# A change to a kernel

A Trainium2 kernel in raw Bass. Each change is traced through the code before it is run; then its result is given, and at the end why.

## The inputs

From the reference program:

~~~python
kernel_name = 'mk_gnn_preln_d4_gnn_r32_9aa2c1'
~~~

The reference program's inputs, by name, type and shape:

~~~text
x: float32 [3125, 256]
src: int32 [50000]
dst: int32 [50000]
edge_attr_5: float32 [50000, 5]
edge_weight: float32 [50000]
L0_gnn_edge_rep: float32 [6250, 256]
L0_gnn_W1: float32 [512, 256]
L0_gnn_g1: float32 [256]
L0_gnn_b1: float32 [256]
L0_gnn_W2a: float32 [256, 512]
L0_gnn_g2a: float32 [512]
L0_gnn_b2a: float32 [512]
L0_gnn_W2b: float32 [512, 256]
L0_gnn_g2b: float32 [256]
L0_gnn_b2b: float32 [256]
L0_gnn_epsilon: float32 []
L1_gnn_lin0_w: float32 [256, 256]
L1_gnn_lin0_b: float32 [256]
L1_gnn_conv_w: float32 [3, 256, 256]
L2_gnn_weight: float32 [256, 256]
L2_gnn_attn_l: float32 [4, 64]
L2_gnn_attn_r: float32 [4, 64]
L3_gnn_W1: float32 [256, 256]
L3_gnn_b1: float32 [256]
L3_gnn_W2: float32 [256, 256]
L3_gnn_b2: float32 [256]
L3_gnn_wa1: float32 [256]
L3_gnn_ba1: float32 [1]
L3_gnn_wa2: float32 [256]
L3_gnn_ba2: float32 [1]
~~~

## The kernel

This version passes the check below. Parts that the changes do not touch are left out, as marked.

~~~python
from contextlib import ExitStack
import concourse.bass as bass
from concourse import mybir
ALU = mybir.AluOpType
ACT = mybir.ActivationFunctionType
F32 = mybir.dt.float32
F32R = mybir.dt.float32r
BF16 = mybir.dt.bfloat16
F16 = mybir.dt.float16
U8 = mybir.dt.uint8
I32 = mybir.dt.int32
AX_X = mybir.AxisListType.X
P = 128
# ... lines 14 to 16 left out
NT = -(-N // P)
NP = NT * P
# ... lines 19 to 22 left out
JH = H // P
# ... lines 24 to 34 left out
assert GRP * NG == NCH and NBAT * 8 == NCH and NPASS * 8 == KS and (NCH * P + NT * (P - 1)) // P <= KS
# ... lines 36 to 38 left out
HEADS = 4
OC = H // HEADS
XW = H + 2 * HEADS
XE = H + HEADS
GROUPS = ((0, 4), (4, 3))
UW = 2 * BLK
RING = 6
# ... lines 46 to 52 left out
assert (NT - 1) % OUTT == 0
LG = 5
AHEAD = 1
DRAIN_AT = 3
NSPLIT = NT // LG
# ... lines 58 to 64 left out
assert len(TESTED) == GRP - SORT_G
# ... lines 66 to 71 left out
MID_W = -(-FIRST_W // NG) * NG + sum(W_MID[k % len(W_MID)] for k in range(LEFT_C))
PAIR_0 = -(-MID_W // (2 * NG))
PAIRS = GRP // 2 - PAIR_0
assert MID_W == PAIR_0 * 2 * NG and GRP % 2 == 0
class Signal:
    def __init__(self, sem):
        self.sem, self.n, self.extra = sem, 0, 0
    def on(self, ins, by=1):
        ins.then_inc(self.sem, by)
        self.n += by
        return self.n + self.extra
def wait(eng, sem, value):
    if isinstance(value, int) and value <= 0:
        return
    eng.wait_ge(sem, value)
def unit_blocks(gi, h):
    b0, nb = GROUPS[gi]
    return range(b0 + 2 * h, min(b0 + nb, b0 + 2 * h + 2))
def unit_keys(gi, h):
    return [(GROUPS[gi][0], j, b) for j in range(JH) for b in unit_blocks(gi, h)]
def group_keys(gi):
    return unit_keys(gi, 0) + unit_keys(gi, 1)
def rows_step(q):
    ts = range(q * LG, (q + 1) * LG)
    order = [(ts[0], "gx")]
# ... lines 97 to 104 stand in the diff
    dense = [key for gi in range(len(GROUPS)) for key in group_keys(gi)]
    plan = []
    def add(stage, keys, who):
        plan.extend((stage, k, who) for k in keys)
    add("ix", [(0,), (1,), (2,)], "V")
    add("base", [(0,)], "V")
    add("erT", tg, "A")
    add("Q", pairs, "A")
    add("hT", tg, "A")
    add("P", pairs, "A")
    add("mean", [(0,), (1,)], "V")
    add("agg0", dense, "V")
    add("h2", [(j, b) for j in range(2 * JH) for b in range(NB)], "A")
    add("h3", [(j, b) for j in range(JH) for b in range(NB)], "A")
    add("back0", pairs, "V")
    add("gT1", tg, "A")
    add("x0", [(j, b) for j in range(JH) for b in range(NB)], "A")
    add("x0n", pairs, "V")
    add("dinv", [(g,) for g in range(-(-NT // 4))], "V")
    for li in range(3):
        add(f"agg1{li}", dense, "V")
# ... lines 126 to 135 stand in the diff
    add("agg3", dense, "V")
    add("back3", pairs, "V")
    return plan
def gnn_kernel(nc, x, src, dst, edge_weight, edge_rep, W1, g1, b1, W2a, g2a, b2a, W2b, g2b, b2b,
               epsilon, lin0_w, lin0_b, conv_w, gat_w, attn_l, attn_r, aW1, ab1, aW2, ab2,
               wa1, ba1, wa2, ba2, out):
    plan = psum_plan()
    number = {(s, k): g for g, (s, k, _) in enumerate(plan)}
    nth, seen = [], {"A": 0, "V": 0}
    for _, _, who in plan:
        seen[who] += 1
        nth.append(seen[who])
    bank_of, prev_of, held = [], [], {}
    for g, (s, _, _) in enumerate(plan):
        k = FRONT_BANKS[g % len(FRONT_BANKS)] if s in FRONT else (g - number["agg0", plan[number["mean", (1,)] + 1][1]]) % 8
        bank_of.append(k)
        prev_of.append(held.get(k))
        held[k] = g
    with ExitStack() as ctx:
        def sb(name, shape, dt=F32):
            return ctx.enter_context(nc.sbuf_tensor(name, shape, dt))
        def sem(name):
            return ctx.enter_context(nc.semaphore(name))
        ctx.enter_context(nc.allow_non_contiguous_dma(reason="channel vectors onto partitions"))
        counts = nc.dram_tensor("counts", (SPARE + NG * P, 1), F32).ap()
# ... lines 161 to 166 left out
        tab_l = nc.dram_tensor("tab_l", (NP, HEADS), F32).ap()
# ... lines 168 to 186 left out
        RA, RB, RC, RD, RE, RF = (k * W_ for k in range(6))
        x_nat = view(RA, NT, H)
        g_nat = view(RB, NT, H)
        gT = view(RC, JH, NP)
# ... lines 191 to 199 left out
        assert PAY2 + 16 * NT <= RING * UW and NCH <= 16 * NT <= BLK
        cells_b = (ring_t[:, R_AT:R_AT + NG * P], view(6 * W_ - NG * P, NG * P))
        cross = [typed(f"cross{k}", reg_at + 4 * (4 * W_ + k * NG * NG * P // 2), NG * NG * P, BF16) for k in range(2)]
        assert NG * NG * P <= W_
# ... lines 204 to 208 left out
        assert 4 * 3 * NCH + 2 * NCH <= 2 * LW
# ... lines 210 to 227 left out
        assert at <= F0 + W_
        tmp_s = [view(at + k * KS, KS) for k in range(2)]; at += 2 * KS
        low_sb = typed("low_sb", reg_at + 4 * at, 4 * P, BF16); at += 2 * P
        assert at <= F0 + 11264
# ... lines 232 to 235 left out
        assert (ZS + SQ) * 2 * H <= 24 * H
# ... lines 237 to 244 left out
        assert at + 5 * P <= 6 * W_ - NG * P
# ... lines 246 to 253 left out
        assert DR + ROWS * UW <= W_ and LD + 2 * UW <= W_ and (ROWS + 2) * UW <= W_
        supT, x0T, dinv_row = view(RD, JH, NP), view(RE, JH, NP), view(RF, DR)
        gT2 = view(RF, JH, NP)
        x_edge, lg_nat, xt_edge = view(RD, NT, H), view(RD + NT * H, NT, HEADS), view(RD + NT * XW, NT, XE)
# ... lines 258 to 264 left out
        wts = sb("wts", [P, 8 * H + 2 * XW + 6 * H + 6 * H])
# ... lines 266 to 270 left out
        gatw = weight(10 * H, JH, XW)
        w31 = weight(10 * H + 2 * XW, JH, H)
        w32 = weight(12 * H + 2 * XW, JH, H)
        CONV = 14 * H + 2 * XW
# ... lines 275 to 287 left out
        assert 10 * NCH <= CONV
# ... lines 289 to 318 left out
        el = sb("el", [P, NT, HEADS])
        al = sb("al", [P, NT, HEADS])
# ... lines 321 to 328 left out
        assert NG * P + P == 2 * 512
# ... lines 330 to 335 left out
        filled, drained_v, drained_a = names("filled", "drained_v", "drained_a")
        drained = {"V": drained_v, "A": drained_a}
        ln_var, ln_std, ln_scale, ln_out = names("ln_var", "ln_std", "ln_scale", "ln_out")
# ... lines 339 to 368 left out
        edge_l = [sem(f"edge_l{s}") for s in range(NSPLIT)]
        edge_x = [sem(f"edge_x{s}") for s in range(NSPLIT)]
# ... lines 371 to 374 left out
        def nat(d, rows=NP):
# ... lines 376 to 384 left out
        def empty_bank(eng, g, also=()):
            eng.wait_ge(filled, g + 1)
            return ps[bank_of[g]]
        def tiles_of(key, per):
            return range(key[-1] * per, min(NT, key[-1] * per + per))
# ... lines 390 to 396 left out
        def wait_unit_used(eng, q):
            pi, gi, t, h = unit(q)
            if t == NT - 1:
                eng.wait_ge(filled, number[passes[pi], unit_keys(gi, h)[-1]] + 1)
# ... lines 401 to 410 left out
        def lhs_step(pi, s):
            return {0: 0, 2: NSPLIT, 3: NSPLIT + NPAIR, 4: NSPLIT + 2 * NPAIR}[pi] + s + 1
        def high_rows(q):
# ... lines 414 to 422 left out
            if pi in (0, 4):
                nc.scalar.activation(high, ring[q % RING][:, 0:w], ACT.Copy).then_inc(rows_high, 1)
# ... lines 425 to 427 left out
        def low_rows(q):
            pi, _, t, _ = unit(q)
            w = unit_width(q)
            rows, high, low = ring[q % RING][:, 0:w], rows_split(pi, q)[:, 0:w].bitcast(F32), low_part(q)[:, 0:w]
            both = pi == 0 and q < GU and q % 2 == 0
            nc.vector.wait_ge(rows_high, q + 2 if both else q + 1)
            if pi in (0, 4):
                nc.vector.tensor_tensor(low, rows, high, ALU.subtract).then_inc(rows_low, 1)
            else:
                nc.vector.scalar_tensor_tensor(low, rows, dinv[:, t:t + 1], high, ALU.mult,
# ... lines 438 to 447 left out
        def _(sp):
# ... lines 449 to 462 left out
            for rows, flat, zeroed, n in ((counts_rows, counts, zeroed_c, NG), (weights_rows, weights, zeroed_w, 2 * NG)):
                for t in range(NT):
                    sp.dma_start(rows[t * P:(t + 1) * P].rearrange("r (a b) -> r a b", a=NB), wide).then_inc(zeroed, 16)
# ... lines 466 to 510 left out
            def load_unit(q):
                pi, gi, t, h = unit(q)
                rows = counts_rows if pi in (0, 4) else weights_rows
# ... lines 514 to 516 left out
                sp.dma_start(ring[q % RING][:, 0:unit_width(q)],
                             rows[t * P:(t + 1) * P, c0:c0 + unit_width(q)]).then_inc(ring_full[q % RING], 16)
# ... lines 519 to 525 left out
                load_pair(i)
            sp.wait_ge(pair_ready, PAIRS)
            sp.wait_ge(cells_ready, GRP)
            sp.wait_ge(zeroed_c, 16 * (NT + 1))
            sp.wait_ge(zeroed_w, 16 * (NT + 1))
            sp.wait_ge(count_added, 16 * NE)
            for q in range(RING):
                load_unit(q)
            sp.dma_start(w2a, W2a.rearrange("(j p) n -> p j n", p=P)).then_inc(w_loaded, 16)
            sp.dma_start(w2b, W2b.rearrange("(j p) n -> p j n", p=P)).then_inc(w_loaded, 16)
            sp.dma_start(lin0, lin0_w.rearrange("(j p) n -> p j n", p=P)).then_inc(w_loaded, 16)
            sp.dma_start(gatw[:, :, 0:H], gat_w.rearrange("(j p) n -> p j n", p=P)).then_inc(w_loaded, 16)
            sp.dma_start(w31, aW1.rearrange("(j p) n -> p j n", p=P)).then_inc(w_loaded, 16)
            sp.dma_start(w32, aW2.rearrange("(j p) n -> p j n", p=P)).then_inc(w_loaded, 16)
            for (name, n), v in zip(VECS, (g2a, b2a, g2b, b2b, lin0_b, ab1, wa1)):
                o = V0[name]
                sp.dma_start(vec[:, o:o + n], v.rearrange("(j p) -> p j", p=P)).then_inc(w_loaded, 16)
            sp.dma_start(epsc[:, 1:2], ba1.unsqueeze(0).to_broadcast([P, 1])).then_inc(w_loaded, 16)
            sp.dma_start(epsc[:, 2:3], ba2.unsqueeze(0).to_broadcast([P, 1])).then_inc(w_loaded, 16)
            for pi in range(4):
                stream(pi)
                if pi == 0:
                    sp.wait_ge(filled, number["Q", (12,)] + 1)
                    sp.dma_start(attn[:, 0, :], attn_l.rearrange("h d -> (h d)").unsqueeze(0).to_broadcast([P, H])).then_inc(gat_loaded, 16)
                    sp.dma_start(attn[:, 1, :], attn_r.rearrange("h d -> (h d)").unsqueeze(0).to_broadcast([P, H])).then_inc(gat_loaded, 16)
            for s in range(NSPLIT):
                sp.wait_ge(ln_out, 2 * NT + (s + 1) * LG)
                sp.dma_start(tab_x[s * LG * P:(s + 1) * LG * P].rearrange("(t p) c -> p t c", p=P),
                             g_nat[:, s * LG:(s + 1) * LG, :]).then_inc(xt_stored, 16)
            sp.wait_ge(drained_a, nth[number["lg", (0,)]])
            sp.dma_start(tab_l.rearrange("(t p) c -> p t c", p=P), lg_nat).then_inc(l_stored, 16)
            sp.wait_ge(filled, number["h3", (JH - 1, NB - 1)] + 1)
            sp.dma_start(ab2row, ab2.unsqueeze(0).to_broadcast([P, H])).then_inc(gat_loaded, 16)
            sp.dma_start(wa2row, wa2.unsqueeze(0).to_broadcast([P, H])).then_inc(gat_loaded, 16)
            stream(4)
            for k, t0 in enumerate(range(0, NT - 1, OUTT)):
                sp.wait_ge(drained_v, nth[number["back3", ((t0 + OUTT - 1) // 2,)]])
                sp.dma_start(out[t0 * P:(t0 + OUTT) * P].rearrange("(t p) c -> p t c", p=P),
                             x_nat[:, t0:t0 + OUTT, :]).then_inc(stored, 16)
            sp.wait_ge(drained_v, nth[number["back3", (NPAIR - 1,)]])
            sp.dma_start(out[(NT - 1) * P:(NT - 1) * P + 48], x_nat[0:48, NT - 1, :]).then_inc(stored, 16)
            sp.dma_start(out[(NT - 1) * P + 48:N], x_nat[48:LAST, NT - 1, :]).then_inc(stored, 16)
            sp.wait_ge(stored, 16 * ((NT - 1) // OUTT + 2))
        @block.gpsimd
        def _(pool):
            pool.memset(ident[:, :], 0.0).then_inc(consts_ready, 1)
            pool.memset(ones[:, :], 1.0).then_inc(consts_ready, 1)
            pool.wait_ge(consts_ready, 2)
            pool.affine_select(out=ident[:, :], in_=ident[:, :], compare_op=ALU.not_equal, fill=1.0,
                               base=0, pattern=[[-1, P]], channel_multiplier=1).then_inc(consts_ready, 1)
            pool.iota(cols[:, :], [[1, P]], base=0, channel_multiplier=0, allow_small_or_imprecise_dtypes=True).then_inc(consts_ready, 1)
            pool.affine_select(out=prior[:, :], in_=ones[:, :], compare_op=ALU.is_gt, fill=0.0,
                               base=0, pattern=[[-1, P]], channel_multiplier=1).then_inc(consts_ready, 1)
            pool.affine_select(out=after_p[:, :], in_=ones[:, :], compare_op=ALU.is_gt, fill=0.0,
                               base=0, pattern=[[1, P]], channel_multiplier=-1).then_inc(consts_ready, 1)
            pool.iota(steps[:, :], [[1, KS]], base=0, channel_multiplier=0, allow_small_or_imprecise_dtypes=True).then_inc(consts_ready, 1)
            pool.iota(my_row, [[0, 1]], base=0, channel_multiplier=1, allow_small_or_imprecise_dtypes=True).then_inc(consts_ready, 1)
            pool.iota(spare, [[P, NG]], base=SPARE, channel_multiplier=1, allow_small_or_imprecise_dtypes=True).then_inc(consts_ready, 1)
            pool.iota(k_col, [[P, 4]], base=0, channel_multiplier=1, allow_small_or_imprecise_dtypes=True).then_inc(consts_ready, 1)
# ... lines 585 to 636 left out
                add_weights(W_MID[k % len(W_MID)])
            assert done_w == MID_W
            add_weights(NE)
            pool.memset(i_src[:, :], N).then_inc(gi_cleared, 1)
            pool.memset(i_dst[:, :], N).then_inc(gi_cleared, 1)
            pool.wait_ge(gi_cleared, 2)
            full = (NT - 1) * P
            for ix, dram in ((i_src, src), (i_dst, dst)):
                pool.dma_start(ix[:, 0:NT - 1], dram[0:full].rearrange("(t p) -> p t", p=P)).then_inc(gi_ready, 16)
                pool.dma_start(ix[0:LAST, NT - 1:NT], dram[full:N].unsqueeze(1)).then_inc(gi_ready, 16)
            pool.wait_ge(gi_ready, 64)
            pool.wait_ge(xt_stored, 16 * NSPLIT)
            for s in range(NSPLIT + 1):
                for t in range(s * LG, (s + 1) * LG) if s < NSPLIT else ():
                    pool.indirect_dma_start(x_edge[:, t, :], None, tab_x,
                                            bass.IndirectOffsetOnAxis(ap=i_dst[:, t:t + 1], axis=0)).then_inc(edge_x[s], 16)
                if s == 1:
                    pool.wait_ge(l_stored, 16)
                for t in range((s - 1) * LG, s * LG) if s else ():
                    pool.indirect_dma_start(el[:, t, :], None, tab_l,
                                            bass.IndirectOffsetOnAxis(ap=i_src[:, t:t + 1], axis=0)).then_inc(edge_l[s - 1], 16)
            pool.wait_ge(ln_out, 4 * NT)
            pool.tensor_tensor(x_nat, x_nat, g_nat, ALU.add).then_inc(x_plus, 1)
        @block.scalar
        def _(act):
# ... lines 662 to 668 stand in the diff
                        act.activation(g_nat[:, t, :], x_nat[:, t, :], ACT.Relu, bias=sc[:, 3, t:t + 1],
                                       scale=sc[:, 2, t:t + 1]).then_inc(ln_out, 1)
                    if stage:
                        copy_groups(q * LG // 4)
                copied = [0]
                def copy_groups(upto):
                    for g in range(copied[0], upto):
                        ts = tiles_of((g,), 4)
                        for j in range(JH):
                            bank = empty_bank(act, number[stage, (j, g)])
                            emptied(act.activation(dest[:, j, ts[0] * P:(ts[-1] + 1) * P], bank[:, 0:len(ts) * P], ACT.Copy))
                    copied[0] = upto
                if stage == "hT":
                    act.wait_ge(drained_v, 3)
                before(0)
                for q in range(NT // LG):
                    act.wait_ge(ln_var, k * (NT // LG) + q + 1)
                    ts = slice(q * LG, (q + 1) * LG)
                    act.activation(sc[:, 1, ts], sc[:, 0, ts], ACT.Sqrt).then_inc(ln_std, 1)
                    if q + 1 < NT // LG:
# ... lines 689 to 694 stand in the diff
            def copy_rows(q):
                for t, stage in rows_step(q):
                    bank = empty_bank(act, number[stage, (t,)])
                    if stage == "gx":
                        emptied(act.activation(edge_T[t % 2], bank[:, 0:H], ACT.Copy))
                    else:
                        emptied(act.activation(xt_edge[:, t, :], bank[:, 0:XE], ACT.Copy))
            def copy_pairs(stage, dest):
                for g in range(-(-NT // 2)):
                    q = number[stage, (g,)]
                    bank = empty_bank(act, q)
                    ts = tiles_of((g,), 2)
                    emptied(act.activation(dest[:, ts[0]:ts[-1] + 1, :],
                                           bank[:, 0:len(ts) * H].rearrange("p (t c) -> p t c", c=H), ACT.Copy))
            def load_rows(dst_t, dram, s):
                act.dma_start(dst_t[:, 0:NT - 1, :], nat(dram)).then_inc(s, 16)
                act.dma_start(dst_t[0:48, NT - 1, :], dram[(NT - 1) * P:(NT - 1) * P + 48]).then_inc(s, 16)
                act.dma_start(dst_t[48:LAST, NT - 1, :], dram[(NT - 1) * P + 48:N]).then_inc(s, 16)
            act.wait_ge(memset_done, 1)
            load_rows(x_nat, x, x_loaded)
            act.wait_ge(cells_ready_cp, 1)
            act.dma_start(cells[0:3 * P].rearrange("(b p) e -> p b e", p=P), cell_cp[:, 0:3, :]).then_inc(cells_stored, 16)
            act.dma_start(cells[3 * P:NCH], cell_cp[0:NCH - 3 * P, 3, :]).then_inc(cells_stored, 16)
            def load_cells(g):
                wait(act, same_ready, cells_free(g))
                k, _ = cells_slot(g)
                act.dma_start(cells_b[k], cells[g * NG:(g + 1) * NG].rearrange("a e -> (a e)").unsqueeze(0).to_broadcast([P, NG * P])).then_inc(r_loaded[k], 16)
            load_rows(er_nat, edge_rep[0:N], er_loaded)
            act.wait_ge(cells_stored, 32)
            load_cells(0)
            for g in range(-(-NT // 4)):
                ts = tiles_of((g,), 4)
                for j in range(JH):
                    bank = empty_bank(act, number["erT", (j, g)])
                    emptied(act.activation(erT[:, j, ts[0] * P:(ts[-1] + 1) * P], bank[:, 0:len(ts) * P], ACT.Copy))
            load_cells(1)
            copy_pairs("Q", q_nat)
            layernorm(0, stage="hT", dest=gT)
            load_cells(2)
            copy_pairs("P", g_nat)
# ... lines 735 to 737 left out
            act.dma_start(nat(tab_p), g_nat[:, 0:NT - 1, :]).then_inc(tables_stored, 16)
            act.dma_start(tab_p[(NT - 1) * P:(NT - 1) * P + 48], g_nat[0:48, NT - 1, :]).then_inc(tables_stored, 16)
            act.dma_start(tab_p[(NT - 1) * P + 48:N], g_nat[48:LAST, NT - 1, :]).then_inc(tables_stored, 16)
            load_cells(4)
            for i in range(NBAT):
                act.wait_ge(unit_ready, i + 1)
                for c in range(8 * i, 8 * i + 8):
                    wait(act, sorted_n, c - 7)
                    h, u = hot_l[c % 8], unit_hot[i % 2][:, c % 8 * P:(c % 8 + 1) * P]
                    act.activation(h[:, 0:P], u, ACT.Copy, scale=pay1[:, c:c + 1])
                    act.activation(h[:, P:2 * P], u, ACT.Copy, scale=pay2[:, c:c + 1]).then_inc(lanes_ready, 1)
                if i % 3 == 0:
                    load_cells(EARLY + i // 3 + 2)
                if i == 30:
                    act.wait_ge(centred, 2)
                    act.wait_ge(tables_stored, 16 * 4)
                    act.activation(lhs_r[RB][:, :], q_nat, ACT.Copy).then_inc(q_high_ready, 1)
# ... lines 755 to 768 left out
            act.activation(gT[:, :, :], gT[:, :, :], ACT.Identity, scale=epsc[:, 3:4]).then_inc(gT_scaled, 1)
            def high_lhs(pi, s, dest, got):
                act.wait_ge(lhs_in, lhs_step(pi, s))
                act.activation(dest, got, ACT.Copy).then_inc(lhs_high, 1)
# ... lines 773 to 779 left out
            for q in range(PU):
                if q % ROWS == 0 and q // ROWS < NSPLIT:
                    high_step(0, q // ROWS)
                high_rows(q)
            for stage, dest, nj in (("h2", h2T, 2 * JH), ("h3", h3T, JH)):
                if stage == "h3":
                    act.wait_ge(filled, number["h2", (2 * JH - 1, NB - 1)] + 1)
                for j in range(nj):
                    for b in range(NB):
                        bank = empty_bank(act, number[stage, (j, b)])
                        emptied(act.activation(dest[:, j, b * BLK:(b + 1) * BLK], bank[:, 0:BLK], ACT.Copy))
                    r = j if stage == "h2" else 2 * JH + j
                    act.wait_ge(bnn_var, r + 1)
                    act.activation(sc[:, 1, j:j + 1], sc[:, 0, j:j + 1], ACT.Sqrt).then_inc(bnn_std, 1)
                    act.wait_ge(bnn_scale, r + 1)
                    for b in range(NB):
                        act.activation(dest[:, j, b * BLK:(b + 1) * BLK], dest[:, j, b * BLK:(b + 1) * BLK], ACT.Relu,
                                       bias=sc[:, 3, j:j + 1], scale=sc[:, 2, j:j + 1]).then_inc(bnn_relu, 1)
            layernorm(1, stage="gT1", dest=gT)
            act.wait_ge(w_loaded, 16 * LOADS)
            act.wait_ge(bnn_relu, 3 * JH * NB)
            act.wait_ge(filled, number["h3", (JH - 1, NB - 1)] + 1)
            for j in range(JH):
                for b in range(NB):
                    bank = empty_bank(act, number["x0", (j, b)])
                    emptied(act.activation(x0T[:, j, b * BLK:(b + 1) * BLK], bank[:, 0:BLK], ACT.Relu,
                                           bias=vec[:, V0["lin0_b"] + j:V0["lin0_b"] + j + 1]))
            for q in range(PU, PU + ROWS):
                high_rows(q)
            for li in range(3):
                for gi in range(NPAIR) if li else ():
                    ts = slice(2 * gi, min(NT, 2 * gi + 2))
                    high_lhs(1 + li, gi, lhs_split(1, 0)[:, ts, :], out_pair[gi % 2][:, 0:ts.stop - ts.start, :])
                high_pass(1 + li, ROWS)
                if li < 2:
                    for q in range((2 + li) * PU, (2 + li) * PU + ROWS):
                        high_rows(q)
# ... lines 817 to 828 stand in the diff
            for j in range(JH):
                for b in range(NB):
                    bank = empty_bank(act, number["xi", (j, b)])
                    emptied(act.activation(xiT[:, j, b * BLK:(b + 1) * BLK], bank[:, 0:BLK], ACT.Identity,
                                           bias=vec[:, V0["ab1"] + j:V0["ab1"] + j + 1]))
            for b in range(NB):
                bank = empty_bank(act, number["a1", (b,)])
                emptied(act.activation(a1row[:, b * BLK:(b + 1) * BLK], bank[:, 0:BLK], ACT.Identity,
                                       bias=epsc[:, 1:2]))
            act.wait_ge(drained_a, nth[number["a1", (NB - 1,)]])
            def sigmoid(u):
                if u >= ROWS:
                    act.wait_ge(att_mul, u - ROWS + 1)
                _, gi, t, h = unit(u)
                if gi == 0 and h == 0 and t % LG == 0:
                    act.wait_ge(xj_ready, t // LG + 1)
                c0 = unit_blocks(gi, h)[0] * BLK
                act.activation(att[u % ROWS][:, 0:unit_width(u)], a1row[:, c0:c0 + unit_width(u)], ACT.Sigmoid,
                               bias=a2[:, t:t + 1]).then_inc(att_sig, 1)
            for u in range(AHEAD):
                sigmoid(u)
            for u in range(PU):
                if u + AHEAD < PU:
                    sigmoid(u + AHEAD)
                high_rows(4 * PU + u)
        @block.tensor
        def _(pe):
            def open_bank(g):
                if prev_of[g] is not None:
                    pe.wait_ge(drained[plan[prev_of[g]][2]], nth[prev_of[g]])
                return ps[bank_of[g]]
            def to_T(stage, src_nat, done, base, groups=range(-(-NT // 4))):
                for gi in groups:
                    for j in range(JH):
                        bank = open_bank(number[stage, (j, gi)])
                        ts = tiles_of((gi,), 4)
                        for t in ts:
                            if done is not None:
                                pe.wait_ge(done, base + t + 1)
                            m = pe.transpose(bank[:, (t - ts[0]) * P:(t - ts[0] + 1) * P],
                                             src_nat[:, t, j * P:(j + 1) * P], ident[:, :])
                        m.then_inc(filled, 1)
            def node_rows(stage, lhs, rhs, width=H, per=2, nk=JH, base=0, block_ready=None):
                for gi in range(-(-NT // per)):
                    bank = open_bank(number[stage, (gi,)])
                    ts = tiles_of((gi,), per)
# ... lines 875 to 881 left out
                    m.then_inc(filled, 1)
            def wait_block(name, b):
                for b0, nb in GROUPS:
                    if b0 <= b < b0 + nb:
                        pe.wait_ge(drained_v, nth[number[name, (b0, JH - 1, b)]])
            def node_cols(stage, w, rhs, nj, nk, relu_ready=None, block_ready=None):
                for j in range(nj):
                    for b in range(NB):
                        bank = open_bank(number[stage, (j, b)])
# ... lines 891 to 897 left out
                        m.then_inc(filled, 1)
            def back(stage, src_T, block_ready=None, tail=None, relu_ready=None):
                for gi in range(-(-NT // 2)):
                    bank = open_bank(number[stage, (gi,)])
                    ts = tiles_of((gi,), 2)
# ... lines 903 to 912 left out
                    m.then_inc(filled, 1)
            def dense(pi):
                name = passes[pi]
                for q in range(pi * PU, (pi + 1) * PU):
                    _, gi, t, h = unit(q)
                    blocks = unit_blocks(gi, h)
                    if gi == 0 and h == 0:
                        if pi == 1:
                            pe.wait_ge(drained_v, nth[number["x0n", (t // 2,)]])
# ... lines 922 to 925 left out
                    for j in range(JH):
                        lhs = [lhs_split(pi, part)[:, t, j * P:(j + 1) * P] for part in range(2)]
                        for part, rows in ((0, high), (0, low), (1, high)):
                            for b in blocks:
                                g = number[name, (GROUPS[gi][0], j, b)]
                                first = t == 0 and part == 0 and rows is high
                                last = t == NT - 1 and part == 1
                                bank = open_bank(g) if first else ps[bank_of[g]]
                                c = (b - blocks[0]) * BLK
                                m = pe.matmul(bank[:, 0:BLK], lhs[part], rows[:, c:c + BLK], start=first, stop=last)
                                if last:
                                    m.then_inc(filled, 1)
# ... lines 938 to 950 left out
            for f, (flat, ready) in enumerate(((f_dst, (raw_cvt, 1)), (f_src, (raw_cvt, 2)), (raw_w, (raw_ready, 16 * 9)))):
                bank = open_bank(number["ix", (f,)])
# ... lines 953 to 955 left out
                m.then_inc(filled, 1)
            bank = open_bank(number["base", (0,)])
            pe.wait_ge(totals_ready, NT)
            pe.matmul(bank[:, 0:NT], after_p[:, :], tot[:, :], start=True, stop=True)
            pe.matmul(bank[:, 32:32 + NT], ones[:, :], tot[:, :], start=True, stop=True).then_inc(filled, 1)
            group_totals(0)
            pe.wait_ge(er_loaded, 48)
            to_T("erT", er_nat, None, 0)
            pe.wait_ge(w1_signed, 1)
            pe.wait_ge(drained_a, nth[number["erT", (JH - 1, 6)]])
            node_rows("Q", erT, w1, base=JH)
            to_T("hT", g_nat, ln_out, 0)
            pe.wait_ge(drained_a, nth[number["hT", (JH - 1, 6)]])
            node_rows("P", gT, w1)
            group_totals(1)
            for k, nat_t in enumerate((g_nat, q_nat)):
                bank = open_bank(number["mean", (k,)])
                pe.wait_ge(drained_a, nth[number["P" if k == 0 else "Q", (NPAIR - 1,)]])
                for t in range(NT):
                    m = pe.matmul(bank[:, 0:H], ones[:, :], nat_t[:, t, :], start=(t == 0), stop=(t == NT - 1))
                m.then_inc(filled, 1)
            group_totals(2)
            pe.wait_ge(drained_v, nth[number["mean", (1,)]])
# ... lines 979 to 1060 left out
                                      skip_group_check=True)
                m.then_inc(pair_tot, 1)
            for i in range(PAIRS):
                pair_totals(i)
            dense(0)
            pe.wait_ge(w_loaded, 16 * LOADS)
            node_cols("h2", w2a, uT, 2 * JH, JH, block_ready="agg0")
            node_cols("h3", w2b, h2T, JH, 2 * JH, relu_ready=(2 * JH - 1) * NB)
            back("back0", h3T, tail=tail0, relu_ready=(3 * JH - 1) * NB)
            to_T("gT1", g_nat, ln_out, NT)
            pe.wait_ge(drained_a, nth[number["gT1", (JH - 1, 6)]])
            node_cols("x0", lin0, gT, JH, JH)
            pe.wait_ge(drained_a, nth[number["x0", (JH - 1, NB - 1)]])
            pe.wait_ge(sup_tail, 1)
            back("x0n", x0T)
            for gi in range(-(-NT // 4)):
                bank = open_bank(number["dinv", (gi,)])
                ts = tiles_of((gi,), 4)
                for t in ts:
                    m = pe.matmul(bank[:, (t - ts[0]) * P:(t - ts[0] + 1) * P],
                                  dinv[:, t:t + 1].to_broadcast([P, P]), ident[:, :], start=True, stop=True)
                m.then_inc(filled, 1)
            for li in range(3):
                dense(1 + li)
                if li == 0:
# ... lines 1086 to 1098 stand in the diff
                for t, stage in rows_step(q):
                    bank = open_bank(number[stage, (t,)])
                    if stage == "xt":
                        pe.wait_ge(drained_a, nth[number["gx", (t,)]])
                    for k in range(JH):
                        if stage == "gx":
                            m = pe.transpose(bank[:, k * P:(k + 1) * P], x_edge[:, t, k * P:(k + 1) * P], ident[:, :])
                        else:
# ... lines 1107 to 1116 stand in the diff
            for b in range(NB):
                bank = open_bank(number["a1", (b,)])
                for k in range(JH):
                    pe.wait_ge(xi_ready, k * NB + b + 1)
                    m = pe.matmul(bank[:, 0:BLK], vec[:, V0["wa1"] + k:V0["wa1"] + k + 1].to_broadcast([P, P]),
                                  xiT[:, k, b * BLK:(b + 1) * BLK], start=(k == 0), stop=(k == JH - 1))
                m.then_inc(filled, 1)
            dense(4)
            back("back3", outT, block_ready="agg3", tail=out_t)
        @block.vector
        def _(v):
            step = Signal(ctx.enter_context(nc.semaphore("dve_step")))
            loop_signals = [step]
            def do(ins):
                v.wait_ge(step.sem, step.on(ins))
            def emptied(ins):
                ins.then_inc(drained_v, 1)
            def after(g):
                v.wait_ge(drained_v, nth[g])
            def layernorm(k, ready=lambda q: None):
                def scales(q):
                    ts = slice(q * LG, (q + 1) * LG)
                    v.wait_ge(ln_std, k * (NT // LG) + q + 1)
                    do(v.reciprocal(sc[:, 2, ts], sc[:, 1, ts]))
                    v.scalar_tensor_tensor(sc[:, 3, ts], mv[:, ts, 0], -1.0, sc[:, 2, ts], ALU.mult, ALU.mult).then_inc(ln_scale, 1)
                for q in range(NT // LG):
                    ready(q)
                    ts = slice(q * LG, (q + 1) * LG)
                    for t in range(q * LG, (q + 1) * LG):
                        last = v.bn_stats(stats[:, t, :], x_nat[:, t, :])
                    do(last)
                    for t in range(q * LG, (q + 1) * LG):
                        last = v.bn_aggr(mv[:, t, :], stats[:, t, :])
                    do(last)
                    v.tensor_scalar(sc[:, 0, ts], mv[:, ts, 1], BN_EPS, None, ALU.add).then_inc(ln_var, 1)
                    if q:
                        scales(q - 1)
                scales(NT // LG - 1)
            def pair_bank(stage, gi):
                bank = empty_bank(v, number[stage, (gi,)])
                ts = tiles_of((gi,), 2)
# ... lines 1158 to 1160 left out
            def add_pairs(stage, pairs):
                for gi in pairs:
                    ts, got = pair_bank(stage, gi)
                    emptied(v.tensor_tensor(x_nat[:, ts, :], x_nat[:, ts, :], got, ALU.add))
                after(number[stage, (pairs[-1],)])
# ... lines 1166 to 1178 left out
            d_bank = empty_bank(v, number["ix", (0,)])
            i_hi, t_dst = scan[0].bitcast(I32), scan[1]
            emptied(v.tensor_copy(t_dst, d_bank[:, 0:NCH]))
# ... lines 1182 to 1188 left out
            s_bank = empty_bank(v, number["ix", (1,)])
            do(v.scalar_tensor_tensor(t_cell, t_dst, float(LD), s_bank[:, 0:NCH], ALU.mult, ALU.add))
            do(v.scalar_tensor_tensor(t_wc, s_bank[:, 0:NCH], float(LD), t_dst, ALU.mult, ALU.add))
            emptied(v.tensor_scalar(i_hi, s_bank[:, 0:NCH], float(PAT), None, ALU.add))
# ... lines 1193 to 1200 left out
            w_bank = empty_bank(v, number["ix", (2,)])
            emptied(v.tensor_copy(t_w, w_bank[:, 0:NCH]))
# ... lines 1203 to 1250 left out
            bank = empty_bank(v, number["base", (0,)])
# ... lines 1252 to 1257 left out
            emptied(v.scalar_tensor_tensor(at_0, first, float(P), bank[:, 0:NT], ALU.mult, ALU.add))
# ... lines 1259 to 1265 left out
            layernorm(0)
# ... lines 1267 to 1279 left out
            v.wait_ge(filled, number["erT", (JH - 1, 6)] + 1)
# ... lines 1281 to 1285 left out
            def centre(k, nat_t):
                bank = empty_bank(v, number["mean", (k,)])
# ... lines 1288 to 1298 left out
            for k, nat_t in enumerate((g_nat, q_nat)):
# ... lines 1300 to 1467 left out
            def drain_agg0(gi):
                for key in group_keys(gi):
                    bank = empty_bank(v, number["agg0", key])
                    _, j, b = key
                    bs = slice(b * BLK, (b + 1) * BLK)
                    emptied(v.scalar_tensor_tensor(uT[:, j, bs], bank[:, 0:BLK], neg_a[:, j:j + 1], gT[:, j, bs],
                                                   ALU.mult, ALU.add))
            for s in range(NSPLIT):
# ... lines 1476 to 1481 left out
            low_pass(0, NSPLIT * ROWS, drain_agg0)
            v.wait_ge(gat_loaded, 32)
            for k, (side, j) in enumerate((side, j) for side in range(2) for j in range(JH)):
                do(v.tensor_tensor(attn_tmp[:, 0, :], gatw[:, j, 0:H], attn[:, side, :], ALU.mult))
                v.tensor_reduce(gatw[:, j, XW - (side + 1) * HEADS:XW - side * HEADS],
                                attn_tmp[:, 0, :].rearrange("p (h d) -> p h d", h=HEADS), AX_X, ALU.add).then_inc(gat_w_ready, 1)
                v.wait_ge(gat_w_ready, k + 1)
            for r, (stage, src_T, nj, gam, bet) in enumerate((("h2", h2T, 2 * JH, "g2a", "b2a"), ("h3", h3T, JH, "g2b", "b2b"))):
                for j in range(nj):
                    for b in range(NB):
                        v.wait_ge(drained_a, nth[number[stage, (j, b)]])
# ... lines 1493 to 1502 left out
            layernorm(1, lambda q: add_pairs("back0", step_pairs(q)))
            v.wait_ge(filled, number["h3", (JH - 1, NB - 1)] + 1)
            v.memset(x0T[:, :, LD:NP], 0.0)
            v.memset(supT[:, :, LD:NP], 0.0).then_inc(sup_tail, 1)
            v.wait_ge(filled, number["x0", (JH - 1, NB - 1)] + 1)
            for gi in range(NPAIR):
                ts, got = pair_bank("x0n", gi)
                do(v.tensor_copy(lhs_split(1, 0)[:, ts, :], got))
                emptied(v.tensor_tensor(lhs_split(1, 1)[:, ts, :], got, lhs_split(1, 0)[:, ts, :].bitcast(F32),
                                        ALU.subtract))
            for gi in range(-(-NT // 4)):
                bank = empty_bank(v, number["dinv", (gi,)])
# ... lines 1515 to 1522 left out
                emptied(ins)
            after(number["dinv", (6,)])
            def drain_agg1(li, gi):
                for key in group_keys(gi):
                    bank = empty_bank(v, number[f"agg1{li}", key])
# ... lines 1528 to 1531 left out
                    emptied(v.scalar_tensor_tensor(supT[:, j, bs], x0T[:, j, bs], ALPHA, supT[:, j, bs],
# ... lines 1533 to 1541 left out
            for li in range(3):
# ... lines 1543 to 1546 left out
                for gi in range(NPAIR) if li < 2 else ():
# ... lines 1548 to 1551 left out
                    emptied(v.scalar_tensor_tensor(pair, got, 0.0, lhs_split(1, 0)[:, ts, :].bitcast(F32), ALU.max, ALU.add))
# ... lines 1553 to 1558 left out
            def last_layer(q):
                for gi in step_pairs(q):
                    ts, got = pair_bank("cv2", gi)
                    emptied(v.scalar_tensor_tensor(x_nat[:, ts, :], got, 0.0, x_nat[:, ts, :], ALU.max, ALU.add))
                after(number["cv2", (step_pairs(q)[-1],)])
            layernorm(2, last_layer)
            def logits(q):
                ts = slice(q * LG, (q + 1) * LG)
                v.wait_ge(edge_l[q], 16 * LG)
                v.wait_ge(drained_a, nth[number["xt", ((q + 1) * LG - 1,)]])
                do(v.tensor_tensor(al[:, ts, :], el[:, ts, :], xt_edge[:, ts, H:XE], ALU.add))
                do(v.scalar_tensor_tensor(al[:, ts, :], al[:, ts, :], 0.01, al[:, ts, :], ALU.mult, ALU.max))
                do(v.tensor_reduce(am[:, 0, ts], al[:, ts, :], AX_X, ALU.max))
                v.tensor_tensor(al[:, ts, :], al[:, ts, :], bcast(am[:, 0, ts], HEADS), ALU.subtract).then_inc(exp_in, 1)
            def by_head(rows):
                return rows.rearrange("p t (h c) -> p t h c", h=HEADS)
            def mix_heads(q):
# ... lines 1576 to 1580 left out
                do(v.tensor_tensor(al[:, ts, :], al[:, ts, :], bcast(am[:, 1, ts], HEADS), ALU.mult))
                do(v.tensor_tensor(by_head(mix[:, ts, :]), by_head(xt_edge[:, ts, 0:H]),
                                   al[:, ts, :].unsqueeze(3).to_broadcast([P, LG, HEADS, OC]), ALU.mult))
                do(v.tensor_tensor(mix[:, ts, 0:2 * OC], mix[:, ts, 0:2 * OC], mix[:, ts, 2 * OC:H], ALU.add))
                do(v.tensor_tensor(mix[:, ts, 0:OC], mix[:, ts, 0:OC], mix[:, ts, OC:2 * OC], ALU.add))
                do(v.tensor_tensor(by_head(x_nat[:, ts, :]), by_head(x_nat[:, ts, :]),
                                   mix[:, ts, 0:OC].unsqueeze(2).to_broadcast([P, LG, HEADS, OC]), ALU.add))
            v.wait_ge(xt_stored, 16 * NSPLIT)
            layernorm(3, mix_heads)
            v.wait_ge(gat_loaded, 64)
            products = [w2a_flat[:, k * H:(k + 1) * H] for k in range(4)] + [w2b[:, 2, :]]
            for s in range(NSPLIT):
                ts = slice(s * LG, (s + 1) * LG)
                for gi in step_pairs(s):
                    pair, got = pair_bank("xj", gi)
                    n = pair.stop - pair.start
                    emptied(v.tensor_tensor(xj_nat[:, pair, :], got, ab2row.unsqueeze(1).to_broadcast([P, n, H]), ALU.add))
# ... lines 1598 to 1608 left out
            low_step(4, NSPLIT - 1)
            for j in range(JH):
                for b in range(NB):
                    v.wait_ge(drained_a, nth[number["xi", (j, b)]])
# ... lines 1613 to 1615 left out
            def drain_out(gi):
                for key in group_keys(gi):
                    bank = empty_bank(v, number["agg3", key])
                    _, j, b = key
                    emptied(v.tensor_copy(outT[:, j, b * BLK:(b + 1) * BLK], bank[:, 0:BLK]))
# ... lines 1621 to 1659 left out
~~~

## The check

Each version is built for the chip and then run in the instruction-level simulator with its race detector on. The run must end, and the outputs must be finite and agree with the reference within bounds. A version can fail by a data race, a semaphore race, a deadlock, NaN or inf, wrong values, a read of memory that it has not written, or a refusal by the build. The simulator fills memory that was never written with NaN and refuses most reads of bytes that still belong to an earlier tile.

## Change 1, to the kernel above

~~~diff
--- before.py
+++ after.py
@@ -97,8 +97,9 @@
     for t in ts[1:]:
         order += [(t, "gx"), (t - 1, "xt")]
     return order + [(ts[-1], "xt")]
-def normed_groups(q):
-    return range(max(0, q - 3) * LG // 4, -(-NT // 4) if q == NSPLIT else max(0, q - 2) * LG // 4)
+LAST_ORDER = (("rows", 0), ("rows", 1), ("rows", 2), ("rows", 3), ("normed", range(0, 1)), ("rows", 4),
+              ("normed", range(1, 2)), ("normed", range(2, 3)), ("normed", range(3, 7)))
+assert NSPLIT == 5 and -(-NT // 4) == 7
 def psum_plan():
     tg = [(j, g) for g in range(-(-NT // 4)) for j in range(JH)]
     pairs = [(g,) for g in range(-(-NT // 2))]
@@ -126,10 +127,12 @@
         add(f"cv{li}", pairs, "V")
     add("gT2", tg, "A")
     add("lg", [(0,)], "A")
-    for q in range(NSPLIT + 1):
-        for t, stage in rows_step(q) if q < NSPLIT else ():
-            add(stage, [(t,)], "A")
-        add("gT3", [(j, g) for g in normed_groups(q) for j in range(JH)], "A")
+    for what, q in LAST_ORDER:
+        if what == "rows":
+            for t, stage in rows_step(q):
+                add(stage, [(t,)], "A")
+        else:
+            add("gT3", [(j, g) for g in q for j in range(JH)], "A")
     add("xj", pairs, "V")
     add("xi", [(j, b) for j in range(JH) for b in range(NB)], "A")
     add("a1", [(b,) for b in range(NB)], "A")
@@ -662,7 +665,7 @@
             act_step = Signal(ctx.enter_context(nc.semaphore("act_step")))
             def emptied(ins):
                 ins.then_inc(drained_a, 1)
-            def layernorm(k, before=lambda q: None, stage=None, dest=None):
+            def layernorm(k, before=lambda q: None, stage=None, dest=None, behind=lambda q: None):
                 def apply(q):
                     act.wait_ge(ln_scale, k * (NT // LG) + q + 1)
                     for t in range(q * LG, (q + 1) * LG):
@@ -689,6 +692,7 @@
                         before(q + 1)
                     if q:
                         apply(q - 1)
+                    behind(q)
                 apply(NT // LG - 1)
                 if stage:
                     copy_groups(-(-NT // 4))
@@ -817,12 +821,16 @@
             layernorm(2, stage="gT2", dest=gT2)
             bank = empty_bank(act, number["lg", (0,)])
             emptied(act.activation(lg_nat.rearrange("p t c -> p (t c)"), bank[:, 0:NT * HEADS], ACT.Copy))
+            def rows_ahead(q):
+                if q + 2 < NSPLIT:
+                    copy_rows(q + 2)
             def exponentials(q):
-                copy_rows(q)
                 act.wait_ge(exp_in, q + 1)
                 ts = slice(q * LG, (q + 1) * LG)
                 act.activation(al[:, ts, :], al[:, ts, :], ACT.Exp).then_inc(exp_out, 1)
-            layernorm(3, exponentials, "gT3", gT)
+            copy_rows(0)
+            copy_rows(1)
+            layernorm(3, exponentials, "gT3", gT, rows_ahead)
             act.wait_ge(x_plus, 1)
             for s in range(NSPLIT):
                 high_step(4, s)
@@ -1086,13 +1094,16 @@
                     pe.wait_ge(conv_loaded, 16)
                 node_rows(f"cv{li}", supT, conv, base=li * JH, block_ready=f"agg1{li}")
             pe.wait_ge(gat_w_ready, 2 * JH)
-            to_T("gT2", g_nat, ln_out, 2 * NT)
-            bank = open_bank(number["lg", (0,)])
-            pe.wait_ge(drained_a, nth[number["gT2", (JH - 1, 6)]])
-            for t in range(NT):
-                for k in range(JH):
-                    m = pe.matmul(bank[:, t * HEADS:(t + 1) * HEADS], gT2[:, k, t * P:(t + 1) * P], gatw[:, k, XE:XW],
-                                  start=(k == 0), stop=(k == JH - 1))
+            logit_bank = open_bank(number["lg", (0,)])
+            for g in range(-(-NT // 4) + 1):
+                if g < -(-NT // 4):
+                    to_T("gT2", g_nat, ln_out, 2 * NT, groups=(g,))
+                if g:
+                    pe.wait_ge(drained_a, nth[number["gT2", (JH - 1, g - 1)]])
+                    for t in tiles_of((g - 1,), 4):
+                        for k in range(JH):
+                            m = pe.matmul(logit_bank[:, t * HEADS:(t + 1) * HEADS], gT2[:, k, t * P:(t + 1) * P],
+                                          gatw[:, k, XE:XW], start=(k == 0), stop=(k == JH - 1))
             m.then_inc(filled, 1)
             def edge_rows(q):
                 pe.wait_ge(edge_x[q], 16 * LG)
@@ -1107,10 +1118,11 @@
                             m = pe.matmul(bank[:, 0:XE], edge_T[t % 2][:, k * P:(k + 1) * P], gatw[:, k, 0:XE],
                                           start=(k == 0), stop=(k == JH - 1))
                     m.then_inc(filled, 1)
-            for q in range(NSPLIT + 1):
-                if q < NSPLIT:
+            for what, q in LAST_ORDER:
+                if what == "rows":
                     edge_rows(q)
-                to_T("gT3", g_nat, ln_out, 3 * NT, groups=normed_groups(q))
+                else:
+                    to_T("gT3", g_nat, ln_out, 3 * NT, groups=q)
             pe.wait_ge(drained_a, nth[number["gT3", (JH - 1, 6)]])
             node_rows("xj", gT, w32)
             node_cols("xi", w31, gT, JH, JH)
~~~

### Trace

**Step 1. The hunks in order.**
- Hunk 1: `normed_groups` becomes the constant `LAST_ORDER`, with an assert on `NSPLIT` and the group count.
- Hunk 2: `psum_plan` lists the gx/xt and gT3 entries in `LAST_ORDER`. This leaves their numbers, banks and `nth` as they were. The entries `gT2` and `lg` are untouched.
- Hunk 3: `layernorm` on the scalar engine gains a `behind` callback.
- Hunk 4: `behind(q)` runs after `apply(q - 1)`.
- Hunk 5: `copy_rows` leaves `exponentials`. Steps 0 and 1 are copied up front, and steps 2 to 4 from `rows_ahead`.
- Hunk 6: the tensor engine opens the `lg` bank before the gT2 transposes, then interleaves the lg matmuls with the gT2 groups. It touches `drained_a`, `filled`, `gT2`, `gatw` and one PSUM bank.
- Hunk 7: the tensor engine follows `LAST_ORDER` for edge rows and gT3.

**Step 2. The numbers.** `gatw = weight(10 * H, JH, XW)` is followed by `w31 = weight(10 * H + 2 * XW, JH, H)`, so JH = 2. Likewise `w32` sits 2·H after `w31`. The new assert takes NSPLIT = 5 and 7 groups of four tiles. `NSPLIT = NT // LG` with LG = 5 and `(NCH...)` aside, the loops `range(NT // LG)` must cover every tile, so NT = 25, and 25 gives seven groups and 13 pairs. The assert agrees with that. `tg` therefore has 14 entries, in the order (0,0), (1,0), (0,1), (1,1), and so on to (1,6).

**Step 3. LAST_ORDER against the scalar engine (hunks 1 to 5, 7).** Does the plan order equal the order in which the scalar engine drains? The code runs `copy_rows(0)`, `copy_rows(1)`, then `layernorm(3, ...)`.
- q=0: sqrt, exponentials 1, no apply, `behind(0)` copies rows 2.
- q=1: `apply(0)` with `copy_groups(0)`, which is empty, then rows 3.
- q=2: `apply(1)` with `copy_groups(1)`, which is group 0, then rows 4.
- q=3: `apply(2)` with `copy_groups(2)`, group 1; `behind(3)` does nothing, since 5 < 5 is false.
- q=4: `apply(3)` with `copy_groups(3)`, group 2.
- The tail does `apply(4)` and groups 3 to 6.

The drained sequence is rows 0, 1, 2, 3, group 0, rows 4, group 1, group 2, groups 3 to 6. That is `LAST_ORDER` exactly, and the tensor engine walks the same tuple, so `filled`, `nth` and the program orders agree.

**Step 4. Readiness of gT3 groups.** `to_T` waits for `ln_out` at 75 + t + 1. Group 0 needs tiles 0 to 3, given by `apply(0)`. Group 1 needs tile 7, from `apply(1)`, and group 2 needs tile 11, from `apply(2)`. On the scalar engine `apply(1)` lies before rows 4, so the tensor engine's later groups do not hold back a fill that this apply needs. Group 0 needs `apply(0)`, issued at q=1 before rows 3 are copied, and rows 3 are filled before group 0 by the tensor engine. No cycle shows here.

**Step 5. The two-slot `edge_T`.** Can the earlier copy of rows 1 overwrite a slot still being read? The copy for gx(t) writes `edge_T[t % 2]`, last read by the xt(t-2) matmuls. `rows_step` puts xt(t-2) before gx(t), also across a step boundary because each step ends on its last xt. `empty_bank` waits `filled` at gx's number + 1, and the Trainium skill's TensorE page states that matmuls start and complete in program order. That closes the question.

**Step 6. Hunk 6, the early bank.** The new line is `logit_bank = open_bank(number["lg", (0,)])`, now before any gT2 transpose. `open_bank` does:
`pe.wait_ge(drained[plan[prev_of[g]][2]], nth[prev_of[g]])`.
Which entry is `prev_of` for lg? The plan still runs `add("gT2", tg, "A")` and then `add("lg", [(0,)], "A")`. Write G for the number of the first gT2 entry. The 14 gT2 entries take G to G+13, and lg is G+14.

Outside `FRONT`, the bank is `(g - base) % 8`. The definition of `FRONT` is left out, but the base is the number of the entry just after mean, which is agg0's first, so the rotation of eight is laid out from agg0 onward. lg then shares its bank with G+6, and `held[k]` at lg holds exactly G+6. In `tg`, index 6 is (0,3): group 3, j = 0.

**Step 7. Who meets that wait?** The wait is on `drained_a` reaching `nth[G+6]`. Before gT2, `drained_a` can be at most `nth[G] - 1`, because cv2 drains on the vector engine and every earlier "A" entry is done by then. Seven more increments are needed, for G to G+6. They come from `copy_groups` inside `layernorm(2, stage="gT2", dest=gT2)`, where each starts with `bank = empty_bank(act, number[stage, (j, g)])`, that is `eng.wait_ge(filled, g + 1)`.

The scalar engine's first such copy, for entry G, needs `filled` ≥ G+1. `filled` is raised to G+1 only by `m.then_inc(filled, 1)` in `to_T("gT2", ..., groups=(0,))`, which follows `open_bank(lg)` in the tensor engine's own stream.

**Step 8. Any other way out?** Could a later "A" drain lift the count? The next ones in the scalar stream are lg itself and `copy_rows(0)`, both after `layernorm(2, ...)` in program order. The scalar engine cannot reach them without passing the gT2 copies. The only other increments on `drained_a` come through the same `emptied`.

Can the tensor engine's reorder window help? It only moves weight loads ahead of matmuls. The blocked semaphore wait stands in front of the transposes, so nothing there supplies the missing fills.

So the tensor engine waits for seven scalar copies, and the scalar engine waits for the tensor engine's first transpose. The vector engine comes to rest as well: `layernorm(3, mix_heads)` waits on `exp_out` or `edge_l` data that depends on lg and x_edge work further down. The removed form opened the bank after all 14 fills, when G+6 was filled and its copy was due.

**Step 9. The rest of hunk 6.** The lg matmuls of group g-1 wait on `nth[gT2 (1, g-1)]`, and the last trip g=7 covers group 6, tile 24. `m.then_inc(filled, 1)` comes after the last group, so `filled` would reach G+15 in order. The writes are `[P, 4]` columns at t·4, with start at k = 0 and stop at k = 1 before the next tile, so no two groups are open in the bank at once. Had the bank been reached, though, transposes of G+6 would share it with the logits, because bank (G+14) equals bank (G+6). The hang comes first.

**Step 10. Weighing.** Earlier stages keep their numbers and banks, and `behind` defaults to a no-op in the first three layernorms. The first fault met is the tensor engine's wait in `open_bank(number["lg", (0,)])`. It holds on every schedule and depends on no data. The one unseen piece is `FRONT`, and the base expression points to agg0 as the end of it. The forecast is a deadlock at the gT2 stage.

Verdict before the run: it deadlocks (chance of passing: 3 in 100).

### Result

The version deadlocked.

~~~text
DeadlockException: Deadlock detected!
simulate(): machine quiescent with 21 timeline(s) still parked — deadlock:
  core 0 I-11238: parked on SemWait { wait: SyncWait { sync_type: semaphore, id: 112, ant_name: Some("filled"), wait_mode: sem_ge_imm, wait_value: Some(259), wait_reg: None }, receive_overhead_ns: 8 }
  core 0 I-1602: parked on SemWait { wait: SyncWait { sync_type: semaphore, id: 118, ant_name: Some("ln_out"), wait_mode: sem_ge_imm, wait_value: Some(65), wait_reg: None }, receive_overhead_ns: 0 }
  core 0 I-31538: parked on SemWait { wait: SyncWait { sync_type: semaphore, id: 114, ant_name: Some("drained_a"), wait_mode: sem_ge_imm, wait_value: Some(131), wait_reg: None }, receive_overhead_ns: 12 }
[cut]
~~~

## Trying a fix

Steps 6 to 8 found it. The tensor engine's `drained_a` 131 is `nth` of entry 264, on lg's bank; `filled` 259 is the first gT2 copy, entry 258. The message is cut. A repair must open the bank only after group 3, keeping the interleaving for the later groups.

~~~diff
--- before.py
+++ after.py
@@ -1095,11 +1095,12 @@
                 node_rows(f"cv{li}", supT, conv, base=li * JH, block_ready=f"agg1{li}")
             pe.wait_ge(gat_w_ready, 2 * JH)
-            logit_bank = open_bank(number["lg", (0,)])
             for g in range(-(-NT // 4) + 1):
                 if g < -(-NT // 4):
                     to_T("gT2", g_nat, ln_out, 2 * NT, groups=(g,))
-                if g:
+                if g == 4:
+                    logit_bank = open_bank(number["lg", (0,)])
+                if g > 3:
                     pe.wait_ge(drained_a, nth[number["gT2", (JH - 1, g - 1)]])
-                    for t in tiles_of((g - 1,), 4):
+                    for t in range(4 * (g - 1) if g > 4 else 0, min(NT, 4 * g)):
                         for k in range(JH):
                             m = pe.matmul(logit_bank[:, t * HEADS:(t + 1) * HEADS], gT2[:, k, t * P:(t + 1) * P],
~~~

At g = 4 entries 258 to 267 are already filled, so the scalar engine can drain 264 and 265. Entries 266 to 271 use other banks than lg, and `filled` still rises in number order. All 25 tiles are multiplied once, each after its group's copy. The later order matched in step 3. The main risk is a wait in the left-out part of `mix_heads`, or a fault in the reordered rows that the first one hid. Chance of passing: 88 in 100.

The patched version passed the check.

The run confirms that the later opening removes the deadlock and that the reordered rows hold; the patched version was not run on a chip. It cures the fault. It gives up the overlap of logit groups 0 to 2 with the first transposes: opening at g = 3, after that trip's `to_T`, would also do. "A repair must open the bank only after group 3" is too strong: `bank_of` could instead keep the `gT2` entries to seven of the eight banks and give `lg` the one left. The plan numbers would have to stay, because `filled` counts the fills in number order and `lg` is filled after the `gT2` entries.

## Why change 1 failed

By `open_bank` and `psum_plan`, a bank may be opened only where the fill of its previous holder already stands earlier in the tensor engine's stream, since the engine that drains that holder, here the scalar engine, does so only after its fill. Before the change all 14 `gT2` fills stood in front of the `lg` opening, which kept this order.

A chip would hang too: the semaphore cycle is in the program itself (not run).

The trace in hindsight. The count of the plan puts G at 258 and `nth` of entry 264 at 131, the value in the message, which settles the doubt about the left-out `FRONT`.

Step 8 is false where it says the vector engine rests because "`layernorm(3, mix_heads)` waits on `exp_out` or `edge_l`". It parks earlier, in `layernorm(2, last_layer)`: `scales(3)` needs `ln_std` at 14, and the scalar engine has raised it only to 13.

Step 9's remark on the shared bank holds for change 1, where the transposes of G+6 stand behind the first logit matmuls, so taking out the wait would not be a repair. The patched version keeps the shared bank but puts those transposes and the wait for their copy in front of the first logit matmul.

To carry over. When a bank opening is moved ahead of other fills but its place in the bank plan is kept, work out the bank's previous holder and check that this holder's fill does not come later in the same engine's stream.
